# A change to a kernel

A Trainium2 kernel in raw Bass. Each change is traced through the code before it is run; then its result is given, and at the end why.

## The inputs

From the reference program:

~~~python
kernel_name = 'mk_macaron_d1_jaxref_r8_9a9d88'
~~~

The reference program's inputs, by name, type and shape:

~~~text
L0_attn_X: float32 [16, 256, 256]
L0_attn_Wq: float32 [256, 512]
L0_attn_Wk: float32 [256, 256]
L0_attn_Wv: float32 [256, 256]
L0_attn_Wo: float32 [512, 256]
L0_ffn_w_norm: float32 [256]
L0_ffn_w_router: float32 [256, 32]
L0_ffn_w_gate: float32 [32, 256, 176]
L0_ffn_w_up: float32 [32, 256, 176]
L0_ffn_w_down: float32 [32, 176, 256]
L0_ffn_sw_gate: float32 [256, 704]
L0_ffn_sw_up: float32 [256, 704]
L0_ffn_sw_down: float32 [704, 256]
L0_ffn_w_shared_gate: float32 [256, 1]
~~~

## The kernel

This version passes the check below. Parts that the changes do not touch are left out, as marked.

~~~python
from contextlib import ExitStack
import numpy as np
import concourse.bass as bass
from concourse import mybir
P = 128
F32 = mybir.dt.float32
F32R = mybir.dt.float32r
BF16 = mybir.dt.bfloat16
I32 = mybir.dt.int32
U32 = mybir.dt.uint32
ALU = mybir.AluOpType
ACT = mybir.ActivationFunctionType
AX = mybir.AxisListType
SEQS, SEQ, C = 16, 256, 256
T = SEQS * SEQ
KC = C // P
HEADS, KV_HEADS, HD = 16, 8, 32
REP = HEADS // KV_HEADS
E, TOPK, FE = 32, 4, 176
# ... lines 20 to 22 left out
BLK = 512
NB = T // BLK
TJ = BLK // P
MT = 6
LAST = FS - 5 * P
GU = 2 * MT - 1
# ... lines 29 to 33 left out
QK_SCALE = 256.0 ** -0.5
# ... lines 35 to 44 stand in the diff
def split_matmul(nc, out, w_hi, w_lo, x_hi, x_lo, first, last):
    nc.tensor.matmul(out, w_hi, x_hi, start=first, stop=False)
    nc.tensor.matmul(out, w_lo, x_hi, start=False, stop=False)
    return nc.tensor.matmul(out, w_hi, x_lo, start=False, stop=last)
def setup(nc, m, ins):
    ctx = ExitStack()
    with ctx:
# ... lines 52 to 97 left out
        with nc.Block() as block:
            @block.sync
            def _(sp):
# ... lines 101 to 118 left out
                for dst, src in loads:
                    sp.dma_start(dst, src, allow_slow_non_contiguous=True).then_inc(loaded, 16)
# ... lines 121 to 165 left out
def route_and_shared(nc, m, tag, src, acc, table):
    ctx = ExitStack()
    with ctx:
# ... lines 169 to 172 left out
        def sem(name):
            return ctx.enter_context(nc.semaphore(f"{name}_{tag}"))
# ... lines 175 to 220 left out
        marks = sem("marks")
# ... lines 222 to 227 left out
        z_stored = [sem("z_stored0"), sem("z_stored1")]
        zT_ready = sem("zT_ready")
# ... lines 230 to 240 left out
        scattered = [sem("scattered0"), sem("scattered1")]
        gu_ready = sem("gu_ready")
        silu_ready = sem("silu_ready")
        prod_ready = sem("prod_ready")
        a_hi_ready = sem("a_hi_ready")
        a_lo_ready = sem("a_lo_ready")
# ... lines 247 to 252 stand in the diff
        @block.sync
        def _(sp):
# ... lines 255 to 275 stand in the diff
            for q in range(2):
                sp.wait_ge(z_stored[q], 16 * (NB // 2))
# ... lines 278 to 284 stand in the diff
                wait_apart(pool, entry_ready, b + 1, pool_marks)
                for n in range(TJ * TOPK):
# ... lines 287 to 289 left out
                    ).then_inc(scattered[q], 16)
            last_slot = pool.to_reg(E * CAP - 1)
            roots(0, 0)
            roots(1, 1)
            scatter(0, 0)
# ... lines 295 to 301 stand in the diff
                pool.wait_ge(scattered[q], 16 * TJ * TOPK * (NB // 2))
        @block.tensor
        def _(pe):
            def transposes(b, q):
                pe.wait_ge(z_ready, TJ * (b + 1))
                at_least(pe, lo_ready, KC * b)
                for k in range(KC):
                    for j in range(TJ):
                        last = nc.tensor.transpose(zT[k][:, j * P:(j + 1) * P], z[:, q, j, k * P:(k + 1) * P], m.ident[:])
                    last.then_inc(zT_ready, 1)
            def router(b, q):
                pe.wait_ge(lo_ready, KC * (b + 1))
                at_least(pe, pos_used, b)
                for j in range(TJ):
                    for k in range(KC):
                        at = slice(j * P, (j + 1) * P)
                        last = split_matmul(nc, logits[:, j, :], x_hi[:, q, k, at], x_lo[:, q, k, at],
                                            m.router_hi[:, k, :], m.router_lo[:, k, :], k == 0, k == KC - 1)
                last.then_inc(logits_ready, 1)
            def positions(b):
                pe.wait_ge(mask_ready, b + 1)
                for j in range(TJ):
# ... lines 324 to 326 left out
                    last = nc.tensor.matmul(pos[:, j, :], m.ones_b[:], seen[:], start=False, stop=True)
# ... lines 328 to 347 stand in the diff
                                        m.down_hi[rows_, mt, :], m.down_lo[rows_, mt, :], mt == 0, mt == MT - 1)
                last.then_inc(down_ready, 1)
            def slot_of(b, q, ahead):
                for c in range(GU):
                    gate_up(b, q, c)
                    if ahead and c == 3:
                        transposes(b + 1, 1 - q)
                    if ahead and c == 6:
                        router(b + 1, 1 - q)
                for j in range(TJ):
# ... lines 358 to 363 stand in the diff
            with pe.Fori(0, NB // 2 - 1) as i:
                for q in range(2):
                    slot_of(i * 2 + q, q, True)
            slot_of(NB - 2, 0, True)
# ... lines 368 to 397 stand in the diff
                act.wait_ge(top_ready, b + 1)
                at_least(act, entry_ready, b)
# ... lines 400 to 408 stand in the diff
                    a_hi_part(b, mt - 1)
                    if ahead and mt == 1:
                        x_hi_parts(b + 1, 1 - q)
# ... lines 412 to 425 stand in the diff
            class Chain:
                start = 0
            def step(ins, apart=False):
                ins.then_inc(stat, 1)
                count[0] += 1
                if apart:
                    wait_apart(dve, stat, Chain.start + count[0], marks)
                else:
                    dve.wait_ge(stat, Chain.start + count[0])
            def statistics(b, q, n):
# ... lines 436 to 443 left out
                step(dve.tensor_scalar(var_in[:, q, 0, :], var, LN_EPS, None, ALU.add))
# ... lines 445 to 457 stand in the diff
                                             op0=ALU.mult, op1=ALU.add).then_inc(base_ready, 1)
# ... lines 459 to 479 left out
            def masks(b):
# ... lines 481 to 483 left out
                step(dve.tensor_tensor(
                    chosen[:], m.iota_e[:].unsqueeze(1).to_broadcast([P, TJ * TOPK, E]),
                    top_f[:].rearrange("p j k -> p (j k)").unsqueeze(2).to_broadcast([P, TJ * TOPK, E]), ALU.is_equal))
# ... lines 487 to 493 stand in the diff
                    dve.tensor_tensor(seen[:], seen[:], mask_sum[:], ALU.add)
                dve.tensor_scalar(past[:], pos, float(CAP), NO_SLOT, ALU.is_ge, ALU.mult)
                step(dve.scalar_tensor_tensor(out=place[:], in0=pos, scalar=float(E),
                                              in1=m.iota_e[:].unsqueeze(1).to_broadcast([P, TJ, E]), op0=ALU.mult,
                                              op1=ALU.add))
                step(dve.tensor_tensor(place_all[:], place[:], past[:], ALU.add))
# ... lines 500 to 506 stand in the diff
                dve.tensor_copy(entry[:, q, :, 0], m.tok_f[:, m.turn, :])
# ... lines 508 to 515 left out
                dve.tensor_scalar(m.tok_f[:, m.turn, :], m.tok_f[:, m.turn, :], float(BLK), None, ALU.add
# ... lines 517 to 525 stand in the diff
                else:
# ... lines 527 to 545 stand in the diff
                    a_lo_part(b, mt - 1)
                    if ahead and mt == 1:
# ... lines 548 to 552 left out
                a_lo_part(b, MT - 1)
# ... lines 554 to 580 stand in the diff
        def sb(name, shape, dt):
# ... lines 582 to 584 left out
        def sem(name):
            return ctx.enter_context(nc.semaphore(f"{name}_{tag}"))
        PAIRS = E // 2
        AHEAD = 2
# ... lines 589 to 604 left out
        cur_ready = sem("cur_ready")
        gathered = [sem("gathered0"), sem("gathered1")]
        xT_ready = sem("xT_ready")
        xT_copied = sem("xT_copied")
        gu_done = sem("gu_done")
        silu_done = sem("silu_done")
        prod_done = sem("prod_done")
        prodT_ready = sem("prodT_ready")
        prodT_copied = sem("prodT_copied")
        y_ready = sem("y_ready")
        y_scaled = sem("y_scaled")
        added = sem("added")
        marks = sem("marks")
        block = ctx.enter_context(nc.Block())
        @block.sync
        def _(sp):
# ... lines 621 to 630 left out
            sp.dma_start(slots[:], table.rearrange("(c e) w -> c e w", e=E)).then_inc(table_loaded, 16)
            for q in range(AHEAD):
# ... lines 633 to 649 stand in the diff
                        out=rows[:, q, s, :], out_offset=None, in_=m.z_rows,
                        in_offset=bass.IndirectOffsetOnAxis(ap=cur[:, q, s, 0:1], axis=0),
                        bounds_check=last_row, oob_is_err=False).then_inc(gathered[q], 16)
# ... lines 653 to 660 stand in the diff
                        bounds_check=last_row, oob_is_err=True).then_inc(added, 16)
# ... lines 662 to 665 left out
            with pool.Fori(0, PAIRS // AHEAD - 1) as i:
                for q in range(AHEAD):
                    add(i, q)
                    pool.wait_ge(added, i * (32 * AHEAD) + 32 * (q + 1))
                    fetch(i + 1, q, False)
            for q in range(AHEAD):
                add(PAIRS // AHEAD - 1, q)
# ... lines 673 to 741 stand in the diff
    with ctx:
# ... lines 743 to 746 left out
        def sem(name):
            return ctx.enter_context(nc.semaphore(f"{name}_at"))
        QT = SEQ // P
        GROUPS = 2
# ... lines 751 to 756 stand in the diff
        a = sb("a", [P, QT, C], F32)
# ... lines 758 to 774 left out
        y_hi = sb("y_hi", [P, GROUPS, W], F32R)
        y_lo = sb("y_lo", [P, GROUPS, W], F32R)
        scores = psum("scores", [P, JH, W])
        pv = psum("pv", [P, W])
        den = psum("den", [P, W])
        pj = [psum(f"pj{n}", [P, 2, SEQ]) for n in range(2)]
# ... lines 781 to 784 left out
        marks = sem("marks")
# ... lines 786 to 793 left out
        turned_ready = sem("turned_ready")
# ... lines 795 to 798 left out
        v_copied = sem("v_copied")
# ... lines 800 to 805 left out
        y_ready = sem("y_ready")
        y_hi_ready = sem("y_hi_ready")
        y_lo_ready = sem("y_lo_ready")
        out_ready = sem("out_ready")
        x2_ready = sem("x2_ready")
# ... lines 811 to 814 left out
        def _(sp):
            def load_norm(b, q):
                at_least(sp, a_ready, b - 1)
                sp.dma_start(xn[:, q], seq_rows(src, b)).then_inc(xn_loaded[q], 16)
            def load_residual(b, q, n):
                at_least(sp, stored[q], 16 * n)
                sp.dma_start(xr[:, q], seq_rows(src, b)).then_inc(xr_loaded[q], 16)
            def store(b, q):
                sp.wait_ge(x2_ready, b + 1)
# ... lines 824 to 836 stand in the diff
        @block.tensor
# ... lines 838 to 853 stand in the diff
                    for k in range(KC):
                        if n < PIECES:
                            chunk = 2 * ((n - 1) % PIECES) + c
                            last = split_matmul(nc, bank[:, c, :], m.qk_hi[:, k, chunk, :], m.qk_lo[:, k, chunk, :],
                                                aT_hi[:, k, :], aT_lo[:, k, :], k == 0, k == KC - 1)
                        else:
                            at = slice(c * P, (c + 1) * P)
                            last = split_matmul(nc, bank[:, c, :], aT_hi[:, k, at], aT_lo[:, k, at],
                                                m.v_hi[:, k, :], m.v_lo[:, k, :], k == 0, k == KC - 1)
                last.then_inc(piece_ready, 1)
            def score_unit(b, q, u):
                g, t = u // QT, u % QT
                at_least(pe, capped_ready, b * UNITS + u)
                if u == 0:
                    pe.wait_ge(qk_lo_ready, b * PIECES + PIECES)
                keys = slice(t * P, (t + 1) * P)
                n = REP * (SEQ - t * P)
                for k_part, q_part in ((qk_hi, qk_hi), (qk_lo, qk_hi), (qk_hi, qk_lo)):
                    for j in range(JH):
                        r = slice(j * HD, (j + 1) * HD)
                        last = nc.tensor.matmul(
# ... lines 875 to 877 left out
                last.then_inc(scores_ready, 1)
            def weighted_values(b, q, u):
                g, t = u // QT, u % QT
                pe.wait_ge(probs_ready, b * UNITS + u + 1)
# ... lines 882 to 932 stand in the diff
                act.wait_ge(aT_ready, b + 1)
                at_least(act, piece_ready, 4 * b)
                nc.scalar.copy(aT_hi[:], pj[0][:]).then_inc(aT_hi_ready, 1)
            def qk_hi_part(b, q, n):
                act.wait_ge(roped_ready, b * PIECES + n + 1)
                at_least(act, scores_ready, UNITS * (b - 1))
                c = 2 * ((n - 1) % PIECES)
                nc.scalar.copy(qk_hi[:, q, c:c + 2, :], roped[:, n]).then_inc(qk_hi_ready, 1)
# ... lines 941 to 947 stand in the diff
                at_least(act, exp_ready, b * UNITS + max(u - 1, 0))
                nc.scalar.activation(capped[:, u % 2, :, 0:n], scores[:, :, 0:n], ACT.Tanh,
                                     scale=QK_SCALE / SOFTCAP).then_inc(capped_ready, 1)
            def exponential(b, u):
                act.wait_ge(capped_ready, b * UNITS + u + 1)
                at_least(act, pv_done, b * UNITS + max(u - 1, 0))
                n = REP * (SEQ - u % QT * P)
                nc.scalar.activation(probs[:, u % 2, :, 0:n], capped[:, u % 2, :, 0:n], ACT.Exp,
                                     scale=SOFTCAP).then_inc(exp_ready, 1)
            def y_hi_part(b, g):
# ... lines 958 to 992 stand in the diff
                pool.wait_ge(var_ready, b + 1)
                pool.tensor_tensor(rstd[:], var_in[:], m.neg_half[:, 0, 0:QT], ALU.pow).then_inc(rstd_ready, 1)
            def rope(b, n):
                pool.wait_ge(turned_ready, b * PIECES + n + 1)
                at_least(pool, qk_lo_ready, b * PIECES + (n + 1 - PIECES))
                sin = m.sin[:].unsqueeze(1).to_broadcast([P, 2, SEQ])
                pool.tensor_tensor(by_sin[:, n], turned[:, n], sin, ALU.mult).then_inc(sin_done, 1)
                pool.wait_ge(sin_done, b * PIECES + n + 1)
                pool.tensor_tensor(roped[:, n], by_cos[:, n], by_sin[:, n], ALU.add).then_inc(roped_ready, 1)
            def causal(b, u):
                wait_apart(pool, exp_ready, b * UNITS + u + 1, pool_marks)
                n = REP * (SEQ - u % QT * P)
# ... lines 1005 to 1035 stand in the diff
                ins.then_inc(stat, 1)
                wait_apart(dve, stat, b * 2 + 1, marks)
                for t in range(QT):
                    ins = dve.bn_aggr(moments[:, t, :], stats[:, t, :])
# ... lines 1040 to 1045 stand in the diff
                    ins = dve.tensor_scalar(a[:, t, :], xn[:, q, t, :], moments[:, t, 0:1], rstd[:, t:t + 1],
                                            ALU.subtract, ALU.mult)
                ins.then_inc(a_ready, 1)
            def aT_lo_part(b):
                dve.wait_ge(aT_hi_ready, b + 1)
                dve.tensor_tensor(aT_lo[:], pj[0][:], aT_hi[:].bitcast(F32), ALU.subtract).then_inc(aT_lo_ready, 1)
            def turn(b, n):
# ... lines 1053 to 1059 stand in the diff
                dve.wait_ge(qk_hi_ready, b * PIECES + n + 1)
                c = 2 * ((n - 1) % PIECES)
                dve.tensor_tensor(qk_lo[:, q, c:c + 2, :], roped[:, n], qk_hi[:, q, c:c + 2, :].bitcast(F32),
                                  ALU.subtract).then_inc(qk_lo_ready, 1)
            def divide(b, g):
                dve.wait_ge(pv_done, b * UNITS + QT * (g + 1))
                dve.reciprocal(inv_den[:], den[:]).then_inc(inv_ready, 1)
                dve.wait_ge(inv_ready, b * GROUPS + g + 1)
                at_least(dve, y_hi_ready, b * GROUPS + g)
                dve.tensor_tensor(y[:], pv[:], inv_den[:], ALU.mult).then_inc(y_ready, 1)
            def y_lo_part(b, g):
                dve.wait_ge(y_hi_ready, b * GROUPS + g + 1)
                dve.tensor_tensor(y_lo[:, g, :], y[:], y_hi[:, g, :].bitcast(F32), ALU.subtract).then_inc(y_lo_ready, 1)
# ... lines 1073 to 1108 stand in the diff
    with ctx:
# ... lines 1110 to 1121 left out
        m.o_hi = sb("o_hi", [P, 4, C], F32R)
# ... lines 1123 to 1127 left out
        m.before = sb("before", [P, P], BF16)
# ... lines 1129 to 1140 left out
        m.turn = 0
# ... lines 1142 to 1151 left out
        m.turn = 1
# ... lines 1153 to 1177 left out
~~~

## The check

Each version is built for the chip and then run in the instruction-level simulator with its race detector on. The run must end, and the outputs must be finite and agree with the reference within bounds. A version can fail by a data race, a semaphore race, a deadlock, NaN or inf, wrong values, a read of memory that it has not written, or a refusal by the build. The simulator fills memory that was never written with NaN and refuses most reads of bytes that still belong to an earlier tile.

## Change 1, to the kernel above

~~~diff
--- before.py
+++ after.py
@@ -35,10 +35,14 @@
 FD = FE // 2
 class Memory:
     pass
-def at_least(engine, sem, value):
+CREDIT = 1
+def at_least(engine, sem, value, credit=0):
     if isinstance(value, int) and value <= 0:
         return
-    engine.wait_ge(sem, value)
+    engine.wait_ge(sem, value + credit)
+def give_credit(engine, *sems):
+    for sem in sems:
+        engine.sem_inc(sem, CREDIT)
 def wait_apart(engine, sem, value, marks):
     engine.wait_ge(sem, value)
     engine.sem_inc(marks, 1)
@@ -247,6 +251,7 @@
         down_ready = sem("down_ready")
         out_ready = sem("out_ready")
         out_stored = [sem("out_stored0"), sem("out_stored1")]
+        base_free = sem("base_free")
         def rows(b):
             return bass.ds(b * BLK, BLK)
         block = ctx.enter_context(nc.Block())
@@ -255,21 +260,29 @@
             def load(b, q):
                 at_least(sp, base_ready, TJ * (b - 1))
                 sp.dma_start(x[:, q], src[rows(b), :].rearrange("(j p) c -> p j c", p=P)).then_inc(x_loaded[q], 16)
+            def z_has_been_stored(q, n):
+                sp.wait_ge(z_stored[q], 16 * n)
+            def free_base(q, n):
+                sp.wait_ge(out_stored[q], 16 * n)
+                sp.sem_inc(base_free, 1)
             def store_z(b, q):
                 sp.wait_ge(z_ready, TJ * (b + 1))
                 sp.dma_start(m.z_rows[rows(b), :].rearrange("(j p) c -> p j c", p=P), z[:, q]).then_inc(z_stored[q], 16)
             def store_out(b, q):
-                sp.wait_ge(out_ready, TJ * (b + 1))
+                sp.wait_ge(out_ready, CREDIT + TJ * (b + 1))
                 sp.dma_start(acc[rows(b), :].rearrange("(j p) c -> p j c", p=P), base[:, q]).then_inc(out_stored[q], 16)
+            give_credit(sp, base_free)
             load(0, 0)
             load(1, 1)
             store_z(0, 0)
             with sp.Fori(0, NB // 2 - 1) as i:
                 for q in range(2):
                     b = i * 2 + q
+                    z_has_been_stored(q, i + 1)
                     load(b + 2, q)
                     store_z(b + 1, 1 - q)
                     store_out(b, q)
+                    free_base(q, i + 1)
             store_z(NB - 1, 1)
             store_out(NB - 2, 0)
             store_out(NB - 1, 1)
@@ -278,7 +291,8 @@
                 sp.wait_ge(out_stored[q], 16 * (NB // 2))
         @block.gpsimd
         def _(pool):
-            def roots(b, q):
+            def roots(b, q, n=0):
+                at_least(pool, scattered[q], 16 * TJ * TOPK * n)
                 pool.wait_ge(vars_ready, b + 1)
                 pool.tensor_tensor(rstd[:, q], var_in[:, q], m.neg_half[:], ALU.pow).then_inc(rstd_ready, 1)
             def scatter(b, q):
@@ -295,7 +309,7 @@
             with pool.Fori(0, NB // 2 - 1) as i:
                 for q in range(2):
                     b = i * 2 + q
-                    roots(b + 2, q)
+                    roots(b + 2, q, i + 1)
                     scatter(b + 1, 1 - q)
             scatter(NB - 1, 1)
             for q in range(2):
@@ -328,20 +342,20 @@
                 last.then_inc(pos_ready, 1)
             def gate_up(b, q, c):
                 if c < 3:
-                    at_least(pe, prod_ready, MT * b)
+                    at_least(pe, prod_ready, MT * b, CREDIT)
                 elif c % 2:
                     pe.wait_ge(silu_ready, b * MT + (c - 3) // 2 + 1)
                 else:
-                    pe.wait_ge(prod_ready, b * MT + (c - 3) // 2 + 1)
+                    pe.wait_ge(prod_ready, CREDIT + b * MT + (c - 3) // 2 + 1)
                 for k in range(KC):
                     last = split_matmul(nc, gu[c % 3][:], m.gu_hi[:, k, c, :], m.gu_lo[:, k, c, :],
                                         x_hi[:, q, k, :], x_lo[:, q, k, :], k == 0, k == KC - 1)
                 last.then_inc(gu_ready, 1)
             def down_proj(b, j):
-                at_least(pe, out_ready, TJ * b)
+                at_least(pe, out_ready, TJ * b, CREDIT)
                 for mt in range(MT):
                     if j == 0:
-                        pe.wait_ge(a_lo_ready, b * MT + mt + 1)
+                        pe.wait_ge(a_lo_ready, CREDIT + b * MT + mt + 1)
                     rows_ = slice(0, P if mt < MT - 1 else LAST)
                     at = slice(j * P, (j + 1) * P)
                     last = split_matmul(nc, down[j // 2][:, j % 2, :], a_hi[rows_, mt, at], a_lo[rows_, mt, at],
@@ -358,6 +372,7 @@
                     down_proj(b, j)
                     if ahead and j == 1:
                         positions(b + 1)
+            give_credit(pe, zT_ready, gu_ready, down_ready)
             transposes(0, 0)
             router(0, 0)
             positions(0)
@@ -368,30 +383,29 @@
             slot_of(NB - 1, 1, False)
         @block.scalar
         def _(act):
-            def scale_z(b, q, n):
+            def scale_z(b, q):
                 for j in range(TJ):
                     act.wait_ge(h_ready, b * TJ + j + 1)
                     if j == 0:
-                        at_least(act, zT_ready, KC * (b - 1))
-                        at_least(act, z_stored[q], 16 * n)
+                        at_least(act, zT_ready, KC * (b - 1), CREDIT)
                     nc.scalar.activation(z[:, q, j, :], h[:, j, :], ACT.Copy, scale=rstd[:, q, 1, j:j + 1]).then_inc(z_ready, 1)
             def x_hi_parts(b, q):
                 for k in range(KC):
-                    act.wait_ge(zT_ready, b * KC + k + 1)
+                    act.wait_ge(zT_ready, CREDIT + b * KC + k + 1)
                     if k == 0:
-                        at_least(act, gu_ready, GU * (b - 1))
+                        at_least(act, gu_ready, GU * (b - 1), CREDIT)
                     nc.scalar.activation(x_hi[:, q, k, :], zT[k][:], ACT.Copy, scale=m.w_norm[:, k:k + 1]).then_inc(hi_ready, 1)
             def silu_of(b, mt):
-                act.wait_ge(gu_ready, b * GU + 2 * mt + 1)
-                at_least(act, prod_ready, b * MT + max(mt - 1, 0))
+                act.wait_ge(gu_ready, CREDIT + b * GU + 2 * mt + 1)
+                at_least(act, prod_ready, b * MT + max(mt - 1, 0), CREDIT)
                 c = 2 * mt
                 if mt < MT - 1:
                     nc.scalar.activation(silu[:, mt % 2, :], gu[c % 3][:], ACT.Silu).then_inc(silu_ready, 1)
                 else:
                     nc.scalar.activation(silu[LAST:P, mt % 2, :], gu[c % 3][0:LAST, :], ACT.Silu).then_inc(silu_ready, 1)
             def a_hi_part(b, mt):
-                act.wait_ge(prod_ready, b * MT + mt + 1)
-                at_least(act, down_ready, TJ * b)
+                act.wait_ge(prod_ready, CREDIT + b * MT + mt + 1)
+                at_least(act, down_ready, TJ * b, CREDIT)
                 r = slice(0, P if mt < MT - 1 else LAST)
                 nc.scalar.copy(a_hi[r, mt, :], act_gu[r, mt % 2, :]).then_inc(a_hi_ready, 1)
             def exponentials(b):
@@ -400,9 +414,9 @@
                 nc.scalar.activation(exps[:], d[:], ACT.Exp).then_inc(exps_ready, 1)
                 nc.scalar.activation(exp_top[:], top[:], ACT.Exp).then_inc(exps_ready, 1)
                 nc.scalar.activation(exp_gate[:], gate_in[:], ACT.Exp, scale=-1.0).then_inc(exps_ready, 1)
-            def slot_of(b, q, ahead, n_next):
-                if ahead:
-                    scale_z(b + 1, 1 - q, n_next)
+            def slot_of(b, q, ahead):
+                if ahead:
+                    scale_z(b + 1, 1 - q)
                 silu_of(b, 0)
                 for mt in range(1, MT):
                     silu_of(b, mt)
@@ -412,14 +426,15 @@
                 a_hi_part(b, MT - 1)
                 if ahead:
                     exponentials(b + 1)
-            scale_z(0, 0, 0)
+            give_credit(act, a_hi_ready)
+            scale_z(0, 0)
             x_hi_parts(0, 0)
             exponentials(0)
             with act.Fori(0, NB // 2 - 1) as i:
-                slot_of(i * 2, 0, True, i)
-                slot_of(i * 2 + 1, 1, True, i + 1)
-            slot_of(NB - 2, 0, True, NB // 2 - 1)
-            slot_of(NB - 1, 1, False, 0)
+                for q in range(2):
+                    slot_of(i * 2 + q, q, True)
+            slot_of(NB - 2, 0, True)
+            slot_of(NB - 1, 1, False)
         @block.vector
         def _(dve):
             count = [0]
@@ -445,13 +460,13 @@
                 step(dve.reciprocal(var_in[:, q, 1, :], var_in[:, q, 0, :]))
                 step(dve.tensor_tensor(var_in[:, q, 1, :], var_in[:, q, 1, :], var, ALU.mult))
                 dve.tensor_scalar(var_in[:, q, 1, :], var_in[:, q, 1, :], RMS_EPS, None, ALU.add).then_inc(vars_ready, 1)
-            def normalise(b, q, n):
+            def normalise(b, q):
                 dve.wait_ge(rstd_ready, b + 1)
                 at_least(dve, z_ready, TJ * b)
                 for j in range(TJ):
                     dve.tensor_scalar(h[:, j, :], x[:, q, j, :], moments[:, q, j, 0:1], rstd[:, q, 0, j:j + 1],
                                       ALU.subtract, ALU.mult).then_inc(h_ready, 1)
-                at_least(dve, out_stored[q], 16 * n)
+                at_least(dve, base_free, b - 1, CREDIT)
                 dve.wait_ge(h_ready, TJ * (b + 1))
                 for j in range(TJ):
                     dve.scalar_tensor_tensor(out=base[:, q, j, :], in0=h[:, j, :], scalar=0.5, in1=x[:, q, j, :],
@@ -487,7 +502,7 @@
                 with nc.allow_low_precision(reason="zeros and ones"):
                     dve.tensor_reduce(mask[:], chosen[:].rearrange("p (j k) e -> p j e k", k=TOPK), AX.X,
                                       ALU.add).then_inc(mask_ready, 1)
-            def entries(b, q, n):
+            def entries(b, q):
                 dve.wait_ge(pos_ready, b + 1)
                 step(dve.tensor_reduce(mask_sum[:], mask[:].rearrange("p j e -> p e j"), AX.X, ALU.add))
                 with nc.allow_low_precision(reason="integers up to 32"):
@@ -500,7 +515,6 @@
                 step(dve.tensor_tensor(
                     picked[:].rearrange("p (j k) e -> p j k e", k=TOPK), chosen[:].rearrange("p (j k) e -> p j k e", k=TOPK),
                     place_all[:].unsqueeze(2).to_broadcast([P, TJ, TOPK, E]), ALU.mult))
-                at_least(dve, scattered[q], 16 * TJ * TOPK * n)
                 at_least(dve, entry_ready, b)
                 step(dve.tensor_reduce(slot_f[:], picked[:], AX.X, ALU.add))
                 dve.tensor_copy(slot[:, q, :], slot_f[:])
@@ -517,9 +531,9 @@
                                   ).then_inc(entry_ready, 1)
             def product(b, mt):
                 dve.wait_ge(silu_ready, b * MT + mt + 1)
-                dve.wait_ge(gu_ready, b * GU + min(2 * mt + 2, GU))
-                at_least(dve, a_hi_ready, b * MT + max(mt - 1, 0))
-                at_least(dve, a_lo_ready, b * MT + max(mt - 1, 0))
+                dve.wait_ge(gu_ready, CREDIT + b * GU + min(2 * mt + 2, GU))
+                at_least(dve, a_hi_ready, b * MT + max(mt - 1, 0), CREDIT)
+                at_least(dve, a_lo_ready, b * MT + max(mt - 1, 0), CREDIT)
                 if mt < MT - 1:
                     dve.tensor_tensor(act_gu[:, mt % 2, :], silu[:, mt % 2, :], gu[(2 * mt + 1) % 3][:],
                                       ALU.mult).then_inc(prod_ready, 1)
@@ -527,19 +541,19 @@
                     dve.tensor_tensor(act_gu[0:LAST, mt % 2, :], silu[LAST:P, mt % 2, :], gu[(2 * mt) % 3][LAST:P, :],
                                       ALU.mult).then_inc(prod_ready, 1)
             def a_lo_part(b, mt):
-                dve.wait_ge(a_hi_ready, b * MT + mt + 1)
+                dve.wait_ge(a_hi_ready, CREDIT + b * MT + mt + 1)
                 r = slice(0, P if mt < MT - 1 else LAST)
                 dve.tensor_tensor(a_lo[r, mt, :], act_gu[r, mt % 2, :], a_hi[r, mt, :].bitcast(F32),
                                   ALU.subtract).then_inc(a_lo_ready, 1)
             def outputs(b, q):
                 for j in range(TJ):
-                    dve.wait_ge(down_ready, b * TJ + j // 2 * 2 + 2)
+                    dve.wait_ge(down_ready, CREDIT + b * TJ + j // 2 * 2 + 2)
                     dve.scalar_tensor_tensor(out=base[:, q, j, :], in0=down[j // 2][:, j % 2, :],
                                              scalar=half_gate[:, q, j:j + 1], in1=base[:, q, j, :], op0=ALU.mult,
                                              op1=ALU.add).then_inc(out_ready, 1)
-            def slot_of(b, q, ahead, further, n_next, n_after):
-                if ahead:
-                    normalise(b + 1, 1 - q, n_next)
+            def slot_of(b, q, ahead, further, n_after):
+                if ahead:
+                    normalise(b + 1, 1 - q)
                 product(b, 0)
                 for mt in range(1, MT):
                     product(b, mt)
@@ -554,27 +568,28 @@
                 if further:
                     statistics(b + 2, q, n_after)
                 if ahead:
-                    entries(b + 1, 1 - q, n_next)
+                    entries(b + 1, 1 - q)
                 outputs(b, q)
+            give_credit(dve, prod_ready, out_ready, a_lo_ready)
             step(dve.memset(seen[:], 0.0))
             statistics(0, 0, 0)
-            normalise(0, 0, 0)
+            normalise(0, 0)
             statistics(1, 1, 0)
             x_lo_parts(0, 0)
             top_experts(0)
             masks(0)
-            entries(0, 0, 0)
+            entries(0, 0)
             head, count[0] = count[0], 0
             steps = 5 + 3 + 2 + 8
             with dve.Fori(0, NB // 2 - 1) as i:
                 for q in range(2):
                     Chain.start = i * (2 * steps) + (head + q * steps)
                     count[0] = 0
-                    slot_of(i * 2 + q, q, True, True, i if q == 0 else i + 1, i + 1)
+                    slot_of(i * 2 + q, q, True, True, i + 1)
                     assert count[0] == steps, count
             Chain.start, count[0] = head + (NB - 2) * steps, 0
-            slot_of(NB - 2, 0, True, False, NB // 2 - 1, 0)
-            slot_of(NB - 1, 1, False, False, 0, 0)
+            slot_of(NB - 2, 0, True, False, 0)
+            slot_of(NB - 1, 1, False, False, 0)
 def experts(nc, m, tag, acc, table, ins):
     ctx = ExitStack()
     with ctx:
@@ -633,17 +648,17 @@
                 load(0, q)
             with sp.Fori(1, PAIRS // AHEAD) as i:
                 for q in range(AHEAD):
-                    sp.wait_ge(y_ready, i * (2 * AHEAD) + (2 * q + 2 - 2 * AHEAD))
+                    sp.wait_ge(y_ready, CREDIT + i * (2 * AHEAD) + (2 * q + 2 - 2 * AHEAD))
                     load(i, q)
         @block.gpsimd
         def _(pool):
             def fetch(i, q, first):
                 pair = i * AHEAD + q
                 if not first:
-                    pool.wait_ge(y_scaled, pair * 2 - 2 * AHEAD + 2)
+                    pool.wait_ge(y_scaled, CREDIT + pair * 2 - 2 * AHEAD + 2)
                 pool.tensor_copy(cur[:, q], slots[:, bass.ds(pair * 2, 2), :]).then_inc(cur_ready, 1)
                 if not first:
-                    pool.wait_ge(xT_ready, pair * 2 - 2 * AHEAD + 2)
+                    pool.wait_ge(xT_ready, CREDIT + pair * 2 - 2 * AHEAD + 2)
                 wait_apart(pool, cur_ready, pair + 1, marks)
                 for s in range(2):
                     pool.indirect_dma_start(
@@ -653,8 +668,9 @@
             def add(i, q):
                 for s in range(2):
                     n = i * (2 * AHEAD) + (2 * q + s)
-                    at_least(pool, added, n * 16)
-                    wait_apart(pool, y_scaled, n + 1, marks)
+                    if s or isinstance(n, int):
+                        at_least(pool, added, n * 16)
+                    wait_apart(pool, y_scaled, CREDIT + n + 1, marks)
                     pool.indirect_dma_start(
                         out=acc, out_offset=bass.IndirectOffsetOnAxis(ap=cur[:, q, s, 0:1], axis=0),
                         in_=y[:, q, s, :], in_offset=None, compute_op=ALU.add,
@@ -673,69 +689,72 @@
             pool.wait_ge(added, 16 * E)
         @block.tensor
         def _(pe):
+            give_credit(pe, xT_ready, gu_done, prodT_ready, y_ready)
             with pe.Fori(0, PAIRS // AHEAD) as i:
                 for q in range(AHEAD):
                     n0 = i * (2 * AHEAD) + 2 * q
                     pe.wait_ge(gathered[q], i * 32 + 32)
-                    pe.wait_ge(xT_copied, n0)
+                    pe.wait_ge(xT_copied, CREDIT + n0)
                     for s in range(2):
                         for k in range(KC):
                             last = nc.tensor.transpose(xT_ps[s][:, k, :], rows[:, q, s, k * P:(k + 1) * P], m.ident[:])
                         last.then_inc(xT_ready, 1)
                     pe.wait_ge(w_loaded[q], i * 96 + 96)
-                    pe.wait_ge(prod_done, n0)
+                    pe.wait_ge(prod_done, CREDIT + n0)
                     for s in range(2):
-                        pe.wait_ge(xT_copied, n0 + (s + 1))
+                        pe.wait_ge(xT_copied, CREDIT + n0 + (s + 1))
                         for k in range(KC):
                             last = nc.tensor.matmul(gu_ps[s][:].rearrange("p a f -> p (a f)"), xT[:, s, k, :],
                                                     w_gu[:, q, s, k, :, :].rearrange("p a f -> p (a f)"),
                                                     start=k == 0, stop=k == KC - 1)
                         last.then_inc(gu_done, 1)
                     for s in range(2):
-                        pe.wait_ge(prod_done, n0 + (s + 1))
-                        pe.wait_ge(prodT_copied, n0)
+                        pe.wait_ge(prod_done, CREDIT + n0 + (s + 1))
+                        pe.wait_ge(prodT_copied, CREDIT + n0)
                         for k in range(2):
                             last = nc.tensor.transpose(prodT_ps[s][0:FD, k, :], prod[:, s, k * FD:(k + 1) * FD], m.ident[:])
                         last.then_inc(prodT_ready, 1)
                     for s in range(2):
-                        pe.wait_ge(prodT_copied, n0 + (s + 1))
-                        pe.wait_ge(y_scaled, n0)
+                        pe.wait_ge(prodT_copied, CREDIT + n0 + (s + 1))
+                        pe.wait_ge(y_scaled, CREDIT + n0)
                         for k in range(2):
                             last = nc.tensor.matmul(y_ps[s][:], prodT[:, s, k, :], w_down[:, q, s, k, :], start=k == 0,
                                                     stop=k == 1)
                         last.then_inc(y_ready, 1)
         @block.scalar
         def _(act):
+            give_credit(act, y_scaled)
             with act.Fori(0, PAIRS // AHEAD) as i:
                 for q in range(AHEAD):
                     n0 = i * (2 * AHEAD) + 2 * q
                     for s in range(2):
-                        act.wait_ge(gu_done, n0 + (s + 1))
-                        act.wait_ge(prod_done, n0)
+                        act.wait_ge(gu_done, CREDIT + n0 + (s + 1))
+                        act.wait_ge(prod_done, CREDIT + n0)
                         nc.scalar.activation(silu[:, s, :], gu_ps[s][:, 0, :], ACT.Silu).then_inc(silu_done, 1)
                     for s in range(2):
-                        act.wait_ge(y_ready, n0 + (s + 1))
-                        act.wait_ge(added, i * (32 * AHEAD))
+                        act.wait_ge(y_ready, CREDIT + n0 + (s + 1))
+                        act.wait_ge(cur_ready, i * AHEAD + (q + 1))
                         nc.scalar.activation(y[:, q, s, :], y_ps[s][:], ACT.Copy,
                                              scale=cur[:, q, s, 1:2].bitcast(F32)).then_inc(y_scaled, 1)
         @block.vector
         def _(dve):
+            give_credit(dve, xT_copied, prod_done, prodT_copied)
             with dve.Fori(0, PAIRS // AHEAD) as i:
                 for q in range(AHEAD):
                     n0 = i * (2 * AHEAD) + 2 * q
                     for s in range(2):
-                        dve.wait_ge(xT_ready, n0 + (s + 1))
-                        dve.wait_ge(gu_done, n0)
+                        dve.wait_ge(xT_ready, CREDIT + n0 + (s + 1))
+                        dve.wait_ge(gu_done, CREDIT + n0)
                         for k in range(KC):
                             ins_ = dve.tensor_scalar(xT[:, s, k, :], xT_ps[s][:, k, :], m.w_norm[:, k:k + 1], None, ALU.mult)
                         ins_.then_inc(xT_copied, 1)
                     for s in range(2):
                         dve.wait_ge(silu_done, n0 + (s + 1))
-                        dve.wait_ge(prodT_ready, n0)
+                        dve.wait_ge(prodT_ready, CREDIT + n0)
                         dve.tensor_tensor(prod[:, s, :], silu[:, s, :], gu_ps[s][:, 1, :], ALU.mult).then_inc(prod_done, 1)
                     for s in range(2):
-                        dve.wait_ge(prodT_ready, n0 + (s + 1))
-                        dve.wait_ge(y_ready, n0)
+                        dve.wait_ge(prodT_ready, CREDIT + n0 + (s + 1))
+                        dve.wait_ge(y_ready, CREDIT + n0)
                         dve.tensor_copy(prodT[:, s], prodT_ps[s][0:FD]).then_inc(prodT_copied, 1)
 def attention(nc, m, src, dst):
     ctx = ExitStack()
@@ -751,6 +770,7 @@
         UNITS = GROUPS * QT
         PIECES = 3
         JH = 4
+        PIECE_BANK = (1, 0, 1, 1)
         W = REP * SEQ
         xn = sb("xn", [P, 2, QT, C], F32)
         xr = sb("xr", [P, 2, QT, C], F32)
@@ -824,13 +844,14 @@
                 sp.dma_start(seq_rows(dst, b), xr[:, q]).then_inc(stored[q], 16)
             load_norm(0, 0)
             load_norm(1, 1)
+            for q in range(2):
+                load_residual(q, q, 0)
             with sp.Fori(0, SEQS // 2 - 1) as i:
                 for q in range(2):
-                    load_residual(i * 2 + q, q, i)
                     load_norm(i * 2 + (q + 2), q)
                     store(i * 2 + q, q)
+                    load_residual(i * 2 + (q + 2), q, i + 1)
             for q in range(2):
-                load_residual(SEQS - 2 + q, q, SEQS // 2 - 1)
                 store(SEQS - 2 + q, q)
             for q in range(2):
                 sp.wait_ge(stored[q], 16 * (SEQS // 2))
@@ -838,16 +859,16 @@
         def _(pe):
             def transposes(b):
                 pe.wait_ge(a_ready, b + 1)
-                at_least(pe, v_copied, b)
+                at_least(pe, x2_ready, b - 2)
                 for k in range(KC):
                     for t in range(QT):
                         last = nc.tensor.transpose(pj[0][:, k, t * P:(t + 1) * P], a[:, t, k * P:(k + 1) * P], m.ident[:])
                 last.then_inc(aT_ready, 1)
             def project(b, q, n):
-                bank = pj[1 - n % 2]
+                bank = pj[PIECE_BANK[n]]
                 if n == 0:
+                    at_least(pe, v_copied, b)
                     pe.wait_ge(aT_lo_ready, b + 1)
-                    at_least(pe, x2_ready, b - 1)
                 elif n >= 2:
                     pe.wait_ge(turned_ready, b * PIECES + (n - 1))
                 for c in range(2):
@@ -882,51 +903,60 @@
                 if t == 0:
                     at_least(pe, y_ready, b * GROUPS + g)
                 n = REP * (SEQ - t * P)
-                for bank, ones in ((pv, False), (den, True)):
+                for bank, ones in ((den, True), (pv, False)):
                     for j in range(JH):
                         w = m.ones_f[:] if ones else v[:, q, t, (JH * g + j) * HD:(JH * g + j + 1) * HD]
                         out = bank[j * HD:(j + 1) * HD, :].rearrange("p (r s) -> p r s", r=REP)[:, :, t * P:SEQ]
                         last = nc.tensor.matmul(out, w, probs[:, u % 2, j, 0:n].rearrange("p (r s) -> p r s", r=REP),
                                                 start=t == 0, stop=t == QT - 1)
                 last.then_inc(pv_done, 1)
-            def output(b, ahead):
+            def output(b):
                 pe.wait_ge(y_lo_ready, b * GROUPS + GROUPS)
-                pe.wait_ge(turned_ready, b * PIECES + (2 * PIECES if ahead else PIECES))
+                pe.wait_ge(turned_ready, (b + 2) * PIECES + 2 if not isinstance(b, int) else min(
+                    (b + 2) * PIECES + 2, SEQS * PIECES))
                 for t in range(QT):
                     for g in range(GROUPS):
                         for r in range(REP):
                             at = slice(r * SEQ + t * P, r * SEQ + (t + 1) * P)
                             n = REP * g + r
-                            last = split_matmul(nc, pj[1][:, t, :], y_hi[:, g, at], y_lo[:, g, at], m.o_hi[:, n, :],
+                            last = split_matmul(nc, pj[0][:, t, :], y_hi[:, g, at], y_lo[:, g, at], m.o_hi[:, n, :],
                                                 m.o_lo[:, n, :], n == 0, n == 3)
                 last.then_inc(out_ready, 1)
-            def slot_of(b, q, ahead):
+            def slot_of(b, q, behind=True, ahead=True, further=True):
                 score_unit(b, q, 0)
-                if ahead:
-                    transposes(b + 1)
+                if behind:
+                    weighted_values(b - 1, 1 - q, 3)
+                if ahead:
+                    project(b + 1, 1 - q, 0)
                 score_unit(b, q, 1)
+                if ahead:
+                    project(b + 1, 1 - q, 1)
                 weighted_values(b, q, 0)
-                if ahead:
-                    project(b + 1, 1 - q, 0)
                 score_unit(b, q, 2)
+                if ahead:
+                    project(b + 1, 1 - q, 2)
                 weighted_values(b, q, 1)
-                if ahead:
-                    project(b + 1, 1 - q, 1)
-                    project(b + 1, 1 - q, 2)
                 score_unit(b, q, 3)
+                if behind:
+                    output(b - 1)
                 weighted_values(b, q, 2)
                 if ahead:
                     project(b + 1, 1 - q, 3)
-                weighted_values(b, q, 3)
-                output(b, ahead)
+                if further:
+                    transposes(b + 2)
             transposes(0)
             for n in range(4):
                 project(0, 0, n)
-            with pe.Fori(0, SEQS // 2 - 1) as i:
+            transposes(1)
+            slot_of(0, 0, behind=False)
+            with pe.Fori(0, SEQS // 2 - 2) as i:
                 for q in range(2):
-                    slot_of(i * 2 + q, q, True)
-            slot_of(SEQS - 2, 0, True)
-            slot_of(SEQS - 1, 1, False)
+                    slot_of(i * 2 + (q + 1), 1 - q)
+            slot_of(SEQS - 3, 1)
+            slot_of(SEQS - 2, 0, further=False)
+            slot_of(SEQS - 1, 1, ahead=False, further=False)
+            weighted_values(SEQS - 1, 1, 3)
+            output(SEQS - 1)
         @block.scalar
         def _(act):
             def aT_hi_part(b):
@@ -941,7 +971,7 @@
             def copy_v(b, q):
                 act.wait_ge(piece_ready, 4 * b + 4)
                 at_least(act, pv_done, UNITS * (b - 1))
-                nc.scalar.copy(v[:, q], pj[0][:]).then_inc(v_copied, 1)
+                nc.scalar.copy(v[:, q], pj[PIECE_BANK[3]][:]).then_inc(v_copied, 1)
             def cap(b, u):
                 act.wait_ge(scores_ready, b * UNITS + u + 1)
                 n = REP * (SEQ - u % QT * P)
@@ -958,35 +988,40 @@
                 act.wait_ge(y_ready, b * GROUPS + g + 1)
                 at_least(act, out_ready, b)
                 nc.scalar.copy(y_hi[:, g, :], y[:]).then_inc(y_hi_ready, 1)
-            def slot_of(b, q, ahead):
+            def slot_of(b, q, behind=True, ahead=True, further=True):
                 cap(b, 0)
-                if ahead:
-                    aT_hi_part(b + 1)
                 exponential(b, 0)
                 cap(b, 1)
                 exponential(b, 1)
+                if behind:
+                    y_hi_part(b - 1, 1)
                 cap(b, 2)
                 if ahead:
                     qk_hi_part(b + 1, 1 - q, 0)
                 exponential(b, 2)
+                if ahead:
+                    qk_hi_part(b + 1, 1 - q, 1)
+                cap(b, 3)
+                exponential(b, 3)
                 y_hi_part(b, 0)
-                cap(b, 3)
-                if ahead:
-                    qk_hi_part(b + 1, 1 - q, 1)
-                exponential(b, 3)
                 if ahead:
                     qk_hi_part(b + 1, 1 - q, 2)
                     copy_v(b + 1, 1 - q)
-                y_hi_part(b, 1)
+                if further:
+                    aT_hi_part(b + 2)
             aT_hi_part(0)
             for n in range(PIECES):
                 qk_hi_part(0, 0, n)
             copy_v(0, 0)
-            with act.Fori(0, SEQS // 2 - 1) as i:
+            aT_hi_part(1)
+            slot_of(0, 0, behind=False)
+            with act.Fori(0, SEQS // 2 - 2) as i:
                 for q in range(2):
-                    slot_of(i * 2 + q, q, True)
-            slot_of(SEQS - 2, 0, True)
-            slot_of(SEQS - 1, 1, False)
+                    slot_of(i * 2 + (q + 1), 1 - q)
+            slot_of(SEQS - 3, 1)
+            slot_of(SEQS - 2, 0, further=False)
+            slot_of(SEQS - 1, 1, ahead=False, further=False)
+            y_hi_part(SEQS - 1, 1)
         @block.gpsimd
         def _(pool):
             def root(b):
@@ -1005,31 +1040,33 @@
                 diag = probs[:, u % 2, :, 0:n].rearrange("p j (r s) -> p j r s", r=REP)[:, :, :, 0:P]
                 pool.affine_select(out=diag, in_=diag, compare_op=ALU.is_ge, fill=zero, base=0,
                                    pattern=[[0, JH], [0, REP], [1, P]], channel_multiplier=-1).then_inc(probs_ready, 1)
-            def slot_of(b, ahead, further):
+            def slot_of(b, ahead=True, further=True):
                 causal(b, 0)
                 causal(b, 1)
                 if ahead:
                     rope(b + 1, 0)
+                    rope(b + 1, 1)
+                if further:
+                    root(b + 2)
                 causal(b, 2)
                 if ahead:
-                    rope(b + 1, 1)
                     rope(b + 1, 2)
                 causal(b, 3)
-                if further:
-                    root(b + 2)
             zero = pool.to_reg(0.0)
             root(0)
+            root(1)
             for n in range(PIECES):
                 rope(0, n)
-            root(1)
-            with pool.Fori(0, SEQS // 2 - 1) as i:
+            slot_of(0)
+            with pool.Fori(0, SEQS // 2 - 2) as i:
                 for q in range(2):
-                    slot_of(i * 2 + q, True, True)
-            slot_of(SEQS - 2, True, False)
-            slot_of(SEQS - 1, False, False)
+                    slot_of(i * 2 + (q + 1))
+            slot_of(SEQS - 3)
+            slot_of(SEQS - 2, further=False)
+            slot_of(SEQS - 1, ahead=False, further=False)
         @block.vector
         def _(dve):
-            def norm(b, q, n):
+            def statistics(b, q, n):
                 dve.wait_ge(xn_loaded[q], 16 * (n + 1))
                 for t in range(QT):
                     ins = dve.bn_stats(stats[:, t, :], xn[:, q, t, :])
@@ -1040,6 +1077,7 @@
                 ins.then_inc(stat, 1)
                 dve.wait_ge(stat, b * 2 + 2)
                 dve.tensor_scalar(var_in[:], moments[:, :, 1], LN_EPS, None, ALU.add).then_inc(var_ready, 1)
+            def normalise(b, q):
                 dve.wait_ge(rstd_ready, b + 1)
                 at_least(dve, aT_ready, b)
                 for t in range(QT):
@@ -1053,7 +1091,7 @@
                 dve.wait_ge(piece_ready, b * 4 + n + 1)
                 at_least(dve, roped_ready, b * PIECES + (n + 1 - PIECES))
                 cos = m.cos[:].unsqueeze(1).to_broadcast([P, 2, SEQ])
-                bank = pj[1 - n % 2]
+                bank = pj[PIECE_BANK[n]]
                 dve.tensor_tensor(by_cos[:, n], bank[:], cos, ALU.mult)
                 dve.stream_shuffle(turned[:, n], bank[:], [(i + HD // 2) % HD for i in range(HD)]).then_inc(turned_ready, 1)
             def qk_lo_part(b, q, n):
@@ -1073,36 +1111,52 @@
             def residual(b, q, n):
                 dve.wait_ge(out_ready, b + 1)
                 dve.wait_ge(xr_loaded[q], 16 * (n + 1))
-                dve.tensor_tensor(xr[:, q], xr[:, q], pj[1][:], ALU.add).then_inc(x2_ready, 1)
-            def slot_of(b, q, n, ahead, further):
-                if ahead:
-                    aT_lo_part(b + 1)
+                dve.tensor_tensor(xr[:, q], xr[:, q], pj[0][:], ALU.add).then_inc(x2_ready, 1)
+            def slot_of(b, q, n_behind, n_further, behind=True, ahead=True, further=True):
+                if behind:
+                    divide(b - 1, 1)
+                if ahead:
                     turn(b + 1, 0)
+                if behind:
+                    y_lo_part(b - 1, 1)
+                if ahead:
+                    turn(b + 1, 1)
+                if further:
+                    statistics(b + 2, q, n_further)
+                if ahead:
+                    qk_lo_part(b + 1, 1 - q, 0)
+                    turn(b + 1, 2)
                 divide(b, 0)
                 if ahead:
-                    qk_lo_part(b + 1, 1 - q, 0)
-                    turn(b + 1, 1)
-                    turn(b + 1, 2)
+                    qk_lo_part(b + 1, 1 - q, 1)
                 y_lo_part(b, 0)
-                if ahead:
-                    qk_lo_part(b + 1, 1 - q, 1)
+                if behind:
+                    residual(b - 1, 1 - q, n_behind)
+                if further:
+                    normalise(b + 2, q)
+                if ahead:
                     qk_lo_part(b + 1, 1 - q, 2)
-                divide(b, 1)
-                y_lo_part(b, 1)
                 if further:
-                    norm(b + 2, q, n + 1)
-                residual(b, q, n)
-            norm(0, 0, 0)
+                    aT_lo_part(b + 2)
+            statistics(0, 0, 0)
+            normalise(0, 0)
+            statistics(1, 1, 0)
             aT_lo_part(0)
+            normalise(1, 1)
             for n in range(PIECES):
                 turn(0, n)
                 qk_lo_part(0, 0, n)
-            norm(1, 1, 0)
-            with dve.Fori(0, SEQS // 2 - 1) as i:
-                for q in range(2):
-                    slot_of(i * 2 + q, q, i, True, True)
-            slot_of(SEQS - 2, 0, SEQS // 2 - 1, True, False)
-            slot_of(SEQS - 1, 1, SEQS // 2 - 1, False, False)
+            aT_lo_part(1)
+            slot_of(0, 0, 0, 1, behind=False)
+            with dve.Fori(0, SEQS // 2 - 2) as i:
+                slot_of(i * 2 + 1, 1, i, i + 1)
+                slot_of(i * 2 + 2, 0, i, i + 2)
+            slot_of(SEQS - 3, 1, SEQS // 2 - 2, SEQS // 2 - 1)
+            slot_of(SEQS - 2, 0, SEQS // 2 - 2, 0, further=False)
+            slot_of(SEQS - 1, 1, SEQS // 2 - 1, 0, ahead=False, further=False)
+            divide(SEQS - 1, 1)
+            y_lo_part(SEQS - 1, 1)
+            residual(SEQS - 1, 1, SEQS // 2 - 1)
 def build(nc, ins, out, stages=("r1", "e1", "att", "r2", "e2")):
     m = Memory()
     ctx = ExitStack()
~~~

### Trace

1. Hunks in order.
- Helpers: `at_least` gains `credit`; `give_credit` adds 1 to semaphores.
- Route, sync: `base_free` is new; z stores are waited before `load`; `free_base` follows `store_out`.
- Route, gpsimd: `roots` waits on `scattered[q]`.
- Route, tensor/scalar/vector: waits on prod, out, a_lo, a_hi, gu, down and zT gain CREDIT. `scale_z` drops `z_stored`, `normalise` swaps `out_stored` for `base_free`, `entries` drops `scattered`.
- Experts: credits on the PE, ACT and DVE semaphores; ACT's `added` wait becomes `cur_ready`; the s=0 `added` wait goes for a loop index.
- Attention: `PIECE_BANK = (1, 0, 1, 1)`; `output`/`residual` move from `pj[1]` to `pj[0]`; `v` is read from `pj[1]`; waits move in `transposes` and `project`; all five slot orders are resequenced, and `norm` is split.

2. Do credits match their waits? `give_credit(pe, zT_ready, gu_ready, down_ready)`: the printed waits on these (`scale_z`, `x_hi_parts`, `silu_of`, `product`, `a_hi_part`, `outputs`) all add CREDIT. `prod_ready`, `out_ready`, `a_lo_ready` are credited by DVE and `a_hi_ready` by ACT; every printed wait adds 1. Each credit comes from the engine that makes the later increments, ahead of them in its program. Lines 459 to 479 are left out, so nothing is claimed for them.

3. Is base[:, q] safe without `out_stored` on DVE? SP runs `free_base(q, i + 1)` after `out_stored[q] >= 16(i+1)`, so after block b the count is 1+(b+1). `normalise(b)` needs (b-1)+1 = b, which is 1+((b-2)+1). First trip, b=1: needs 1, the initial credit. Middle, b=4: needs 4, so blocks 0, 1, 2 are freed. Last, b=NB-1: needs NB-1, and the loop frees blocks 0 to NB-3, giving 1+NB-2. Exact. No cycle appears: `load(b+2)` is issued before `store_out(b)`, and `normalise(b+2)`, one slot later, needs that store.

4. Is z[:, q] overwritten before its store ends? `z_has_been_stored(q, i + 1)` precedes `load(b + 2, q)`; that load feeds `statistics(b+2)`, then `roots`, `normalise`, `h_ready`, `scale_z(b+2)`. The store it waits for was issued in the prologue or the previous step. The chain closes it.

5. Slot and entry buffers: `roots(b + 2, q, i + 1)` waits for the scatter of block b, already issued by the preceding `scatter`. `normalise(b+2)` waits for `rstd_ready` and runs on DVE ahead of `entries(b+2)`. Ordered.

6. Experts, y[:, q]: can ACT overwrite y while the add DMA reads it? ACT waits `cur_ready >= 2i+q+1`. Pool reaches that `tensor_copy` in `fetch(i, q)` only after `added >= (i-1)*64+32(q+1)`. For i=1, q=0 this is 32, both adds of pair 0. Ordered. Dropped `added` wait for s=0: at i=0, q=1, n=2 needs 32, and the preceding `pool.wait_ge(added, 32)` supplied it. The peeled tail has integer n and keeps its wait.

7. Credits in experts: xT_ready, gu_done, prodT_ready, y_ready (PE), y_scaled (ACT), xT_copied, prod_done, prodT_copied (DVE). The printed waits in `fetch`, `add`, `load` and the three compute loops all add CREDIT; `silu_done` and `cur_ready` have none and none is given.

8. Attention, pj[0] (2 x 256 fp32, one 2 KiB bank). Steady slot b: project(b+1,1), output(b-1), transposes(b+2). Project 1 has no wait of its own, but project 0 waited `aT_lo_ready` b+2, whose subtraction followed aT_hi's copy. Output waits `turned_ready` (b+1)*3+2, hence turn(b+1,1) is done. `transposes(b+2)` waits `x2_ready` b, the residual of block b-1. All ordered.

9. Attention, pj[1]: pieces 0, 2 and 3. Piece 0 waits `v_copied` b+1 in slot b, that is, copy_v(b). Piece 2 waits turned (b+1)*3+1, that is, turn 0. Piece 3 has `pe.wait_ge(turned_ready, b * PIECES + (n - 1))` with n=3, only two turns. Formerly `pj[1 - n % 2]` put piece 3 in pj[0], whose reader was turn 1, and two turns sufficed. Now the reader to outlast is turn 2, the third. Does another wait cover it?

10. Steady slot: between project 2 and project 3 PE runs `weighted_values(b, q, 2)`. There u=2, t=0, g=1, so `at_least(pe, y_ready, b * GROUPS + g)` needs 2b+1, meaning divide(b,0). DVE issues `turn(b + 1, 2)` before `divide(b, 0)`, and the PSUM page of the Trainium skill calls the VectorE queue strict FIFO; besides, the divide waits for `inv_ready`, behind the turn. The steady trips, first to last, are covered: slot_of(0) needs y_ready 1, slot_of(SEQS-2) needs 2(SEQS-2)+1.

11. Prologue: `for n in range(4): project(0, 0, n)` has no weighted_values in it. n=0 waits aT_lo_ready 1 (the v_copied wait is skipped, value 0); n=1 waits for nothing; n=2 waits turned 1; n=3 waits turned 2. DVE runs `turn(0, 0)`, qk_lo 0, `turn(0, 1)`, qk_lo 1, `turn(0, 2)`. Turned reaches 2 after turn(0,1). Then DVE must wait in qk_lo(0,0,1) for `qk_hi_ready` 2, which needs Pool's rope of piece 1 and an ACT copy. PE meanwhile meets no wait after project 2 but that for turned 2, and starts project 3 into pj[1]. Its first matmul, `k == 0`, overwrites piece 2.

12. Turn(0,2) reads that same `bank = pj[PIECE_BANK[2]]` = pj[1], waiting only for piece_ready 3. Nothing orders this DVE read before project 3's write, nor after it: piece_ready 3 comes from project 2. The PSUM page warns that a TensorE write and a VectorE read on one bank and quadrant collide. So the accesses are unordered, and on the likely timing piece 2 of block 0 is replaced by V values.

13. Remaining places. y_hi/y_lo: `y_hi_part(b, 0)` waits out_ready b, so output(b-1) has finished. rstd: DVE runs normalise(b+1) before statistics(b+2), which gates root(b+2). xr: `load_residual` now follows `store` and waits `stored[q]` 16(i+1), already issued. No deadlock shows: DVE's divide(b,0) needs pv_done from weighted_values(b,1), ahead of PE's y_ready wait.

14. Weighing: the one fault is the attention prologue, where project(0,0,3) overwrites pj[1] with turn(0,2) outstanding. It is unordered on every schedule. Wrong values would follow too, but the race detector should meet the unordered pair first. A data race is forecast.

Verdict before the run: it fails with a data race (chance of passing: 4 in 100).

### Result

The version failed with a data race.

~~~text
PsumBankConflict: PSUM bank conflict (core 0): DVE READ(pj1_at) and the earlier PE WRITE(pj1_at) both use PSUM bank 7, partitions 0-31, and nothing orders them: the earlier instruction is PE instruction #1780 and engine DVE is only synchronized with PE instructions through #1768.
Prior Instruction I-2951 :  PE Matmult out=[dt.float32@pj1_at_set+256:[[512, 128], [1, 256]]] in=[dt.float32r@v_lo_set+256:[[512, 128], [1, 256]], dt.float32r@aT_hi_at_set+384:[[512, 128], [1, 128]]] start_tensor_calc=False stop_tensor_calc=True tile_size=(128, 128) tile_position=(0, 0)  update:S[piece_ready_at]++1
Current Instruction I-4622 : DVE TensorTensor wait:S[piece_ready_at]>=3 out=[dt.float32@by_cos_at_set+1024:[[1536, 128], [1, 512]]] in=[dt.float32@pj1_at_set:[[512, 128], [1, 512]], dt.float32@cos_set:[[256, 128], [0, 2], [1, 256]]] op=AluOpType.mult 
~~~

## Trying a fix

Steps 9, 11 and 12 found this: DVE #I-4622 is turn(0, 2) after `piece_ready_at>=3`; PE #1780 is project(0, 0, 3), synchronized only through #1768. Piece 3 needs three turns. Separately, step 13 misses SP's store(0) blocking load_norm(3), which statistics(3) needs before residual(0).

~~~diff
--- before.py
+++ after.py
@@ -847,9 +847,14 @@
             for q in range(2):
                 load_residual(q, q, 0)
-            with sp.Fori(0, SEQS // 2 - 1) as i:
+            load_norm(2, 0)
+            with sp.Fori(0, SEQS // 2 - 2) as i:
                 for q in range(2):
-                    load_norm(i * 2 + (q + 2), q)
+                    load_norm(i * 2 + (q + 3), 1 - q)
                     store(i * 2 + q, q)
                     load_residual(i * 2 + (q + 2), q, i + 1)
+            load_norm(SEQS - 1, 1)
+            for q in range(2):
+                store(SEQS - 4 + q, q)
+                load_residual(SEQS - 2 + q, q, SEQS // 2 - 1)
             for q in range(2):
                 store(SEQS - 2 + q, q)
@@ -871,5 +876,5 @@
                     pe.wait_ge(aT_lo_ready, b + 1)
                 elif n >= 2:
-                    pe.wait_ge(turned_ready, b * PIECES + (n - 1))
+                    pe.wait_ge(turned_ready, b * PIECES + (1 if n == 2 else PIECES))
                 for c in range(2):
                     for k in range(KC):
~~~

Piece 3 now waits for turn 2, which needs only project 2 and earlier work, so no cycle arises. On SP, load_norm(b + 3) now precedes store(b), so statistics(b + 3) can run before residual(b); its wait for a_ready b + 2 is met by normalise(b + 1), one slot before residual(b). Blocks 0 to 15 are each loaded and stored once. The remaining risk is another hidden fault, including in stages after attention. Chance of passing: 80 in 100.

The patched version passed the check.

The run confirms both hunks together; neither was run alone, the cycle was never seen to hang, and the patched version was not run on a chip. Both cure by order, with no part of the change undone. In the forecast, "one slot before residual(b)" is wrong: `normalise(b + 1)` runs in slot b-1 (for b = 0, in the prologue) and `residual(b)` in slot b+1, two slots later. Moving `statistics(b + 2)` after `residual(b - 1)` is another way to break the cycle, at the price of later statistics; it was not run.

## Why change 1 failed

A PE write must wait for the last reader of the bank that it overwrites. `PIECE_BANK` changed that reader for piece 3; before, it was turn 1 on `pj[0]`, which n-1 turns covered.

The second rule: a queue must issue a load before any wait that is satisfied only by work behind the load's consumer. Formerly `norm(b + 2, q, n + 1)` preceded `residual(b, q, n)`, as `load_norm` preceded `store`.

On a chip nothing holds the write back either: V values can replace piece 2 before turn 2 has read it, and an overlap in time is the PSUM page's TensorE–VectorE collision, with error and wrong reads.

The trace in hindsight. Steps 9, 11 and 12 decided it; the result settles the prologue doubt with the predicted pair.

Step 13 is false in "No deadlock shows", and step 14 in "The one fault". In slot 1 DVE runs `statistics(3, 1, 1)`, waiting `xn_loaded[1]` 32, before `residual(0)`. SP issues `load_norm(3, 1)` only after `store(0, 0)`, which waits `x2_ready` 1 from `residual(0)`: a cycle, by the code; no run showed it, since the race comes earlier. The patched version lacks it: its prologue loads norm 2, and each loop step loads b+3 before `store(b)`.

Step 2 left lines 459 to 479 open, as it said.

To carry over. When a PSUM piece moves to another bank, recount the wait before its write against that bank's last reader, in the prologue too, where later waits that cover the steady loop are absent. When stages shift by a slot, recheck each DMA queue's order against the new order of its consumer.
